# A change to a kernel

A Trainium2 kernel in raw Bass. Each change is traced through the code before it is run; then its result is given, and at the end why.

## The inputs

The reference program's inputs, by name, type and shape:

~~~text
L0_attn_x: float32 [8, 512, 128]
L0_attn_proj_mat: float32 [8, 128]
L0_attn_Wq: float32 [128, 128]
L0_attn_bq: float32 [128]
L0_attn_Wk: float32 [128, 128]
L0_attn_bk: float32 [128]
L0_attn_Wv: float32 [128, 128]
L0_attn_bv: float32 [128]
L0_attn_Wo: float32 [128, 128]
L0_attn_bo: float32 [128]
L0_ffn_W1: float32 [8, 128, 512]
L0_ffn_b1: float32 [8, 512]
L0_ffn_W2: float32 [8, 512, 128]
L0_ffn_b2: float32 [8, 128]
L0_ffn_Wr: float32 [128, 8]
L0_ffn_br: float32 [8]
~~~

## The kernel

This version passes the check below. Parts that the changes do not touch are left out, as marked.

~~~python
import math
from contextlib import ExitStack
import concourse.bass as bass
from concourse import mybir
F32 = mybir.dt.float32
U32 = mybir.dt.uint32
BF16 = mybir.dt.bfloat16
F32R = mybir.dt.float32r
F16 = mybir.dt.float16
ALU = mybir.AluOpType
ACT = mybir.ActivationFunctionType
AX = mybir.AxisListType
P = 128
BATCH, LEN = 8, 512
LT = LEN // P
TILES = BATCH * LT
HEADS, DH = 16, 8
HG = 4
G = HEADS // HG
PADH = P // G
FEAT = 128
PARTS = 2
SPL = PARTS * PARTS
BO_PARTS = 3
PADW = PADH + DH
STK = SPL * G * DH
EXP, HID, HT = 8, 512, 4
UC = 1024
UNITS = 2 * HG * G * LEN // UC
HALF = UNITS // 2
RING = 3
KV_STEP = [4, 5, 6, 7, 8, 9, 10, 11]
KV_LAST = [5, 5, 6, 7, 8, 9, 10, 11]
N_WLOADS = 12
N_SETUP = 5
BO_STEPS = 10
POOL_SQ = (1, 3, 8, 12)
ACT_SQ = (7, 9, 11, 14)
TURN = 1.0 / (2.0 * math.pi * math.sqrt(DH))
MAGIC = 12582912.0
TWO_PI = 6.2831850051879883
EPS = 1e-5
KV_SCALE = 1.0 / FEAT
MAGIC_LAST = 0.5 - 1.0 / 256
TOPK = 2
ROWS = BATCH * LEN
REGION = ROWS + P
XW = P + 3
N_TILES = 72
RUN = 71
UNROLL = 8
RING_X = UNROLL
QUAD = UNROLL // 2
AHEAD = 2
SEND_LAG = 3
AT_W1, AT_B2, AT_B1 = HID, 2 * HID, 2 * HID + P
WROW = AT_B1 + HT
W_RING = 4
NOW = WROW - AT_W1
EARLY_TILES = 40
EARLY_BATCHES = 6
BIAS_E = EXP // 2
ADDS_ON_DVE = (0, 1, 2, 3, 5, 15, 16, 24, 25, 26, 27, 28, 29, 30, 31, 32)
SENDS_AT = 24
READS_AT = 4
SUMS_ON_PE = (4, 6, 7)
LAST_CUT = 3
def slot(phase, u):
    return (UNITS * phase + u) % RING
DVE_SQ = tuple(u for u in range(UNITS) if u not in POOL_SQ + ACT_SQ)
def before(u, whose):
    return sum(x in whose for x in range(u))
def build(nc, x, proj, Wq, bq, Wk, bk, Wv, bv, Wo, bo, W1, b1, W2, b2, Wr, br,
          c_ident, c_negi, c_mask, c_iota, c_base, c_tile, c_tri, c_tok, c_pad, out):
    parts_dram = nc.dram_tensor("parts_dram", [BATCH, 2, HEADS, PARTS, PARTS, DH, LEN], F32).ap()
    routed_dram = nc.dram_tensor("routed_dram", [(EXP + 1) * REGION, XW], F32).ap()
    expert_dram = nc.dram_tensor("expert_dram", [TOPK * ROWS + N_TILES * P, P], F32).ap()
    x_rows = x.rearrange("b (p t) d -> b p t d", t=LT)
    out_rows = out.rearrange("b (p t) d -> b p t d", t=LT)
    ctx = ExitStack()
    with ctx:
        def sb(name, shape, dt=F32):
            return ctx.enter_context(nc.sbuf_tensor(name, shape, dt))
        def sem(name):
            return ctx.enter_context(nc.semaphore(name))
        ident = sb("ident", [P, P])
        negi = sb("negi", [P, P], F16)
        mask = sb("mask", [P, G])
        is_part = sb("is_part", [P, PARTS])
        w_raw = sb("w_raw", [P, 4, P])
        wo_perm = sb("wo_perm", [P, P])
        wT = sb("wT", [P, 3, P])
        woT = sb("woT", [P, P])
        bqk = sb("bqk", [2, P])
        bqk_t = sb("bqk_t", [P, 2])
        bv_raw = sb("bv_raw", [P, P])
        bv_bc = sb("bv_bc", [P, LT, P])
        bo_bc = sb("bo_bc", [P, P])
        pr = sb("pr", [STK, FEAT])
        pr_high = sb("pr_high", [STK, FEAT], F32R)
        pr_part = sb("pr_part", [STK, FEAT])
        proj_stk = sb("proj_stk", [STK, G, FEAT], F32R)
        wr_s = sb("wr_s", [P, EXP])
        br_bc = sb("br_bc", [P, EXP])
        iota = sb("iota", [P, EXP])
        base = sb("base", [P, EXP])
        base_0 = sb("base_0", [P, EXP])
        tile_no = sb("tile_no", [P, N_TILES])
        tri = sb("tri", [P, P], F16)
        ones_b = sb("ones_b", [P, P], F16)
        part_32 = sb("part_32", [P, 1])
        pad_rows = sb("pad_rows", [P, XW])
        rows_s = sb("rows_s", [P, LT, XW])
        ends_u = sb("ends_u", [P, EXP], U32)
        xr_T = sb("xr_T", [P, LEN])
        lg = sb("lg", [P, LT, EXP])
        top8 = sb("top8", [P, LT, EXP])
        idx8 = sb("idx8", [P, LT, EXP], U32)
        pick_no = sb("pick_no", [P, LT, TOPK])
        hot = sb("hot", [P, TOPK, LT, EXP])
        picks = sb("picks", [P, LT * EXP], F16)
        slot_m = sb("slot_m", [P, LT, EXP])
        slot_k = sb("slot_k", [P, TOPK, LT, EXP])
        slots = sb("slots", [P, TOPK, LT], U32)
        b1_raw = sb("b1_raw", [EXP * HT, P])
        b1_s = sb("b1_s", [P, EXP * HT])
        eps_t = sb("eps_t", [P, LT])
        half_t = sb("half_t", [P, LT])
        zero_t = sb("zero_t", [P, LT])
        warm = sb("warm", [P, LT])
        x_all = sb("x_all", [P, TILES, P])
        bias_b = sb("bias_b", [P, LEN])
        bo_3 = sb("bo_3", [2 * PADH + 1, P], BF16)
        ones_3 = sb("ones_3", [2 * PADH + 1, P], BF16)
        xT = sb("xT", [P, LEN])
        qk_f = sb("qk_f", [P, 2, LEN])
        parts = sb("parts", [P, 2, PARTS, LEN], F32R)
        stk = sb("stk", [STK, 2, HG, LEN], F32R)
        experts = sb("experts", [P, EXP, WROW])
        sel = sb("sel", [P, PARTS, STK], F32R)
        v_pad = sb("v_pad", [P, LT, G, HG * PADW])
        turns = sb("turns", [P, 2, UC], F16)
        feats = sb("feats", [P, HALF, 2, UC])
        kvT = sb("kvT", [P, 2, FEAT])
        x_sum = sb("x_sum", [P, 2, 2])
        bv_col = sb("bv_col", [P, 1])
        v_sum = sb("v_sum", [P, 1])
        c_raw = sb("c_raw", [P, 1])
        c_sum = sb("c_sum", [P, 1])
        kv_pad = sb("kv_pad", [P, 2, G, HG * PADW])
        outT = sb("outT", [P, LEN])
        y = sb("y", [P, LT, P])
        stats = sb("stats", [P, LT, 6])
# ... lines 154 to 161 left out
        fflat_early = HALF // 2 * 2 * UC
# ... lines 163 to 193 left out
        ang = ctx.enter_context(nc.psum_tensor("ang", [P, 3, UC], F32))
        misc = ctx.enter_context(nc.psum_tensor("misc", [P, 2, 512], F32))
# ... lines 196 to 243 left out
        def sum_parts(n):
            return (slice(0, LAST_CUT), slice(LAST_CUT, LT)) if n == BATCH - 1 else (slice(0, LT),)
# ... lines 246 to 258 left out
        def entries(engine, table, i, most):
            cols = table[0:1, i * UNROLL:(i + 1) * UNROLL] if isinstance(i, int) \
                else table[0:1, bass.ds(i * UNROLL, UNROLL)]
            return nc.values_load_multi_w_load_instructions(cols, engines=[engine], min_val=0, max_val=most)[1]
# ... lines 263 to 277 left out
        def _(sp):
            sp.dma_start(w_raw[:, 0, :], Wk).then_inc(s["k_in"], 16)
            sp.dma_start(w_raw[:, 1, :], Wq).then_inc(s["qv_in"], 16)
            sp.dma_start(pr[:, :], proj.unsqueeze(0).broadcast_to([G * SPL, DH, FEAT])).then_inc(s["proj_in"], 16)
# ... lines 282 to 294 left out
            def read(b, side, hg):
                hold(sp, "angles", UNITS, b, HALF * side + 2 * hg + 2 - UNITS)
                rows = parts_dram[b, side].rearrange("(a g) j i d n -> a (g j i d) n", a=HG)
                sp.dma_start(stk[:, side, hg, :].bitcast(F32), rows[hg]).then_inc(stk_in[side][hg], 16)
            def at_unit(b, u):
                hold(sp, "angles", UNITS, b, u + 1)
# ... lines 301 to 303 left out
            for side in range(2):
                write(0, side)
                for hg in range(HG):
                    if side or hg:
                        read(0, side, hg)
# ... lines 309 to 328 left out
            def second_side(b):
                for hg in range(HG):
                    at_unit(b, READS_AT + hg)
                    read(b, 1, hg)
                    if hg and b < BATCH - 1:
                        load_expert(3 * (b - 1) + hg - 1)
            def next_batch(b):
# ... lines 336 to 339 left out
                for hg in range(2, HG):
                    at_unit(b - 1, 10 + hg)
                    read(b, 0, hg)
# ... lines 343 to 349 left out
            rows = entries(mybir.EngineType.SP, tab_row, 0, (EXP + 1) * REGION - P)
# ... lines 351 to 358 left out
            for r in range(UNROLL):
                load_tile(0, r, rows[r])
            for i in range(1, N_TILES // UNROLL):
                if i == EARLY_TILES // UNROLL:
                    sp.wait_ge(s["pads_at"], 1)
                    ends = nc.values_load_multi_w_load_instructions(
                        ends_u[0:1, :], engines=[mybir.EngineType.SP], min_val=0, max_val=EXP * REGION - P)[1]
                    for end in ends:
                        sp.dma_start(routed_dram[bass.ds(end, P), :], pad_rows[:, :]).then_inc(s["pads_in"], 16)
                    sp.wait_ge(s["tab_ok"], 4)
                    sp.wait_ge(s["scattered"], 16 * TOPK * TILES)
                    sp.wait_ge(s["pads_in"], 16 * (EXP + 1))
                rows = entries(mybir.EngineType.SP, tab_row, i, (EXP + 1) * REGION - P)
                for r in range(UNROLL):
                    load_tile(i, r, rows[r])
            for r in range(UNROLL):
                sp.wait_ge(y_sem[r], 16 * ((RUN - r + UNROLL - 1) // UNROLL))
            back = expert_dram[0:TOPK * ROWS, :].rearrange("(k b p t) d -> b k p t d", k=TOPK, t=LT, p=P)
            for n in range(BATCH):
                for k in range(TOPK):
                    sp.dma_start(y_back[:, n, k, :, :], back[n, k]).then_inc(y_in_sem[n], 16)
            for n in range(BATCH):
                sp.wait_ge(s["fin_ok"], n + 1)
                if n == BATCH - 1:
                    sp.wait_ge(s["last_ok"], 1)
                sp.dma_start(out_rows[n], y_back[:, n, 1, :, :]).then_inc(s["stored"], 16)
            sp.wait_ge(s["stored"], 16 * BATCH)
        @block.tensor
        def _(pe):
            pe.wait_ge(s["k_in"], 32)
            pe.transpose(raw_bank[0][:, 0:P], w_raw[:, 0, :], ident[:, :])
            pe.wait_ge(s["bias_in"], 32)
            pe.transpose(raw_bank[0][:, P:P + 2], bqk[:, :], ident[0:2, 0:2]).then_inc(s["raw_T"], 1)
            def x_T(b, *free):
                pe.wait_ge(x_rows_in[b], 16)
                if free:
                    wait(pe, *free)
                for t in range(LT):
                    mm = pe.transpose(misc[:, 0, t * P:(t + 1) * P], x_of(b)[:, t, :], ident[:, :])
                mm.then_inc(s["xT_mm"], 1)
            def project(side, bank, b, *free):
                wait(pe, "xT_ev", 1, b, 1)
                wait(pe, *free)
                pe.matmul(misc[:, bank, :], wT[:, side, :], xT[:, :], start=True, stop=True)\
                    .then_inc(s["kq"[side] + "_mm"], 1)
            def v_product(b, bank, *free):
                wait(pe, *free)
                for t in range(LT):
                    mm = pe.matmul(misc[:, bank, t * P:(t + 1) * P], xT[:, t * P:(t + 1) * P], wT[:, 2, :],
                                   start=True, stop=True)
                mm.then_inc(s["v_mm"], 1)
            x_T(0)
            pe.wait_ge(s["qv_in"], 32)
            for i in (1, 2):
                mm = pe.transpose(raw_bank[1][:, (i - 1) * P:i * P], w_raw[:, i, :], ident[:, :])
            mm.then_inc(s["raw_T"], 1)
            project(0, 1, 0, "raw_ev", 0, 0, 1)
            project(1, 0, 0, "raw_ev", 0, 0, 2)
            pe.wait_ge(s["negi_in"], 16)
            def wo_turn():
                pe.wait_ge(s["pad_ok"], 1)
                pe.wait_ge(s["xT_ev"], 2)
                pe.transpose(misc[:, 0, 0:P], wo_perm[:, :], ident[:, :])
                pe.wait_ge(s["b1_in"], 16)
                pe.transpose(misc[:, 0, P:P + EXP * HT], b1_raw[:, :], ident[0:EXP * HT, 0:EXP * HT])\
                    .then_inc(s["raw_T"], 1)
            def first_heads(i):
                if i == 0:
                    pe.wait_ge(s["sel_ok"], 1)
                    pe.wait_ge(s["raw_ev"], 2)
                    pe.wait_ge(s["k_ev"], 1)
                else:
                    pe.wait_ge(s["split"], 1)
                mm = pe.matmul(sel_out, sel[:, i, :], parts[:, 0, i, :], start=(i == 0), stop=(i == PARTS - 1))
                if i == PARTS - 1:
                    mm.then_inc(s["sel_mm"], 1)
            def angles(b, ph, u):
                side, hg, half = u // HALF, u % HALF // 2, u % 2
                if b == 0 and u < 2:
                    pe.wait_ge(s["sel_ev"], u + 1)
                elif u == 0:
                    wait(pe, stk_in[0][0], 16, b, 0)
                elif half == 0:
                    wait(pe, stk_in[side][hg], 16, b, 16)
# ... lines 443 to 453 stand in the diff
                        rows = slice(g * PADH, (g + 1) * PADH)
                        mm = pe.matmul(a[:, t * 512:(t + 1) * 512], proj_stk[rows, g, :], stk[rows, 1, hg, :],
                                       start=True, stop=False, skip_group_check=True)
# ... lines 457 to 465 stand in the diff
                mm.then_inc(s["reduced"], 1)
            def squared(b, u):
                wait(pe, "sq_v", len(DVE_SQ), b, before(u + 1, DVE_SQ))
                wait(pe, "sq_p", len(POOL_SQ), b, before(u + 1, POOL_SQ))
                wait(pe, "sq_a", len(ACT_SQ), b, before(u + 1, ACT_SQ))
            def kv_product(b, u, *free):
                hg, half = u // 2, u % 2
                squared(b, u)
                if u == 0:
                    wait(pe, "v_ev", 1, b, 1)
                    wait(pe, *free)
                for t in range(2):
                    for g in range(G):
                        at = (t * G + g) * FEAT
                        mm = pe.matmul(misc[32 * g:32 * g + 32, 0, 0:2 * FEAT].rearrange("p (a m) -> p a m", a=2),
                                       v_pad[:, 2 * half + t, g, hg * PADH:(hg + 1) * PADH],
                                       feats[:, u, :, at:at + FEAT],
                                       start=(u == 0 and t == 0), stop=(u == HALF - 1 and t == 1),
                                       skip_group_check=True)
                mm.then_inc(s["kvT_mm"], 1)
            def v_total(b, *free):
                wait(pe, *free)
                pe.matmul(misc[:, 1, P:P + 2], wT[:, 2, :], x_sum[:, b % 2, :], start=True, stop=True,
                          skip_group_check=True).then_inc(s["v_sum_mm"], 1)
            def kv_turn(b):
                wait(pe, "kvT_ev", 1, b, 1)
                for a in range(2):
                    mm = pe.transpose(misc[:, 0, a * P:(a + 1) * P], kvT[:, a, :], ident[:, :])
                mm.then_inc(s["kv_mm"], 1)
            def out_product(b, hg, a, *free):
                u = HALF + 2 * hg
                if a == 0:
                    wait(pe, "sines", UNITS, b, u + 2)
                else:
                    squared(b, u + 1)
                if hg == 0 and a == 0:
                    wait(pe, "kv_ev", 1, b, 1)
                    wait(pe, *free)
                for g in range(G):
                    mm = pe.matmul(misc[32 * g:32 * g + 32, 1, :], kv_pad[:, a, g, hg * PADH:(hg + 1) * PADH],
                                   feats[:, 2 * hg + g // 2, a, (g % 2) * LEN:(g % 2 + 1) * LEN],
                                   start=(hg == 0 and a == 0), stop=(hg == HG - 1 and a == 1),
                                   skip_group_check=True)
                if a == 1:
                    mm.then_inc(s["out_mm"], 1)
            def wo_product(b):
                wait(pe, "out_ev", 1, b, 1)
                pe.wait_ge(s["bo_ok"], BO_STEPS)
                pe.matmul(misc[:, 1, :].rearrange("p (t d) -> p t d", t=LT), ones_3[:, :],
                          bo_3[:, :].unsqueeze(1).broadcast_to([2 * PADH + 1, LT, P]),
                          start=True, stop=False, skip_group_check=True)
                for t in range(LT):
                    mm = pe.matmul(misc[:, 1, t * P:(t + 1) * P], outT[:, t * P:(t + 1) * P], woT[:, :],
                                   start=False, stop=(t == LT - 1), skip_group_check=True)
                mm.then_inc(s["wo_mm"], 1)
            def rows_T(b, *free):
                wait(pe, "xn_ok", 1, b, 1)
                wait(pe, *free)
                for t in range(LT):
                    mm = pe.transpose(misc[:, 1, t * P:(t + 1) * P], rows_s[:, t, 0:P], ident[:, :])
                mm.then_inc(s["xr_mm"], 1)
            def logits(b, *free):
                wait(pe, "xr_ev", 1, b, 1)
                wait(pe, *free)
                for t in range(LT):
                    mm = pe.matmul(misc[:, 1, t * EXP:(t + 1) * EXP], xr_T[:, t * P:(t + 1) * P], wr_s[:, :],
                                   start=True, stop=True)
                mm.then_inc(s["lg_mm"], 1)
            def ranks(b, *free):
                wait(pe, "picked", 1, b, 1)
                wait(pe, *free)
                o = misc[:, 1, :]
                n = LT * EXP
                pe.matmul(o[:, 0:n], tri[:, :], picks[:, :], start=True, stop=False, skip_group_check=True)
                for t in range(1, LT):
                    pe.matmul(o[:, t * EXP:n], ones_b[:, :], picks[:, 0:n - t * EXP],
                              start=False, stop=False, skip_group_check=True)
                for t in range(LT):
                    mm = pe.matmul(o[:, n:n + EXP], ones_b[:, :], picks[:, t * EXP:(t + 1) * EXP],
                                   start=False, stop=(t == LT - 1), skip_group_check=True)
                mm.then_inc(s["rk_mm"], 1)
            def bias_partial(h, *free):
                pe.wait_ge(s["w2_in"], 16 * EXP)
                pe.wait_ge(s["b1_ok"], 1)
                wait(pe, *free)
                for x_e in range(h * BIAS_E, (h + 1) * BIAS_E):
                    at = (x_e % BIAS_E) * P
                    for j in range(HT):
                        b1_col = b1_s[:, x_e * HT + j:x_e * HT + j + 1]
                        mm = pe.matmul(misc[32 * j:32 * j + 32, 0, at:at + P], b1_col.broadcast_to([P, 32]),
                                       experts[:, x_e, j * P:(j + 1) * P],
                                       start=True, stop=True, skip_group_check=True)
                mm.then_inc(s["bp_mm"], 1)
            def bias_final(h, *free):
                pe.wait_ge(s["bp_ev"], h + 1)
                wait(pe, *free)
                pe.matmul(misc[:, 1, :], part_32[:, :].broadcast_to([P, P]), bias_part[h], start=True, stop=True)\
                    .then_inc(s["b2_mm"], 1)
            def body(b, ph):
                first = isinstance(b, int) and b == 0
                last = isinstance(b, int) and b == BATCH - 1
                for u in range(UNITS):
# ... lines 568 to 588 left out
                    for step in (k for k, at in enumerate(KV_LAST if last else KV_STEP) if at == u):
# ... lines 590 to 622 left out
            def x_turn(i, r):
                wait(pe, x_in_sem[r % RING_X], 16, i, 16 * (r // RING_X) + 16)
                wait(pe, "xT_e", UNROLL, i, r - 1)
                if i == 0 and r < 2:
                    pe.wait_ge(s["sines"], UNITS * BATCH - 1)
                pe.transpose(xT_bank[r % 2][:, 0:P], xg[:, r % RING_X, 0:P], ident[:, :]).then_inc(s["xT_t"], 1)
            def first_layer(i, r):
# ... lines 630 to 632 left out
                if i == 0 and r < 2:
                    pe.wait_ge(s["sines"], UNITS * BATCH)
                for j in range(HT):
                    mm = pe.matmul(h_bank[r % 2][:, j * P:(j + 1) * P], w_now[:, r % W_RING, j * P:(j + 1) * P],
                                   xgT[:, r % 2, :], start=True, stop=True)
                mm.then_inc(s["h_t"], 1)
            def second_layer(i, r, x_e):
                wait(pe, "h_e", UNROLL, i, r + 1)
                wait(pe, "y_e", UNROLL, i, r - 1)
                for j in range(HT):
                    mm = pe.matmul(y_bank[r % 2][:, 0:P], hidT[:, r % 2, j * P:(j + 1) * P],
                                   expert(x_e)[:, j * P:(j + 1) * P],
                                   start=(j == 0), stop=(j == HT - 1))
                mm.then_inc(s["y_t"], 1)
# ... lines 647 to 677 left out
            for n in SUMS_ON_PE:
                pe.wait_ge(y_in_sem[n], 32)
                for part in sum_parts(n):
                    for k in range(TOPK):
                        mm = pe.matmul(sum_at(n, part), ident[:, :],
                                       y_back[:, n, k, part, :].rearrange("p t d -> p (t d)"),
                                       start=(k == 0), stop=(k == TOPK - 1))
                mm.then_inc(s["sum_mm"], 1)
        @block.scalar
        def _(act):
# ... lines 688 to 700 left out
            def sines(b, ph, u):
                wait(act, "reduced", UNITS, b, u + 1)
                if u < HALF:
                    wait(act, "out_mm", HG, b, u // 2 + 1 - HG)
                else:
                    wait(act, "kvT_mm", HALF, b, u - HALF + 1)
                a = ang[:, slot(ph, u), :]
                f = feats[:, u % HALF, :, :]
                act.activation(f[:, 0, :], a, ACT.Sin, scale=TWO_PI)
                act.activation(f[:, 1, :], a, ACT.Sin, scale=TWO_PI / 2).then_inc(s["sines"], 1)
            def square(b, u):
                if u % UNITS not in ACT_SQ:
                    return
                wait(act, "sines", UNITS, b, u + 1)
                f = feats[:, u % HALF, 1, :]
# ... lines 716 to 736 left out
            for g in range(G):
                act.dma_start(bv_col[g * PADH:(g + 1) * PADH, :],
                              bv.rearrange("(a g d) -> g a d", a=HG, g=G)[g].unsqueeze(2)).then_inc(s["bv_in"], 16)
# ... lines 740 to 746 left out
            for half in range(2):
                at = slice(half * LEN // 2, (half + 1) * LEN // 2)
                act.activation(stk[:, 0, 0, at], sel_out[:, at], ACT.Copy).then_inc(s["sel_ev"], 1)
            def body(b, ph):
                first = isinstance(b, int) and b == 0
                last = isinstance(b, int) and b == BATCH - 1
                for u in range(UNITS):
# ... lines 754 to 778 left out
            def gates(i, q):
                at = slice(q * QUAD, (q + 1) * QUAD)
                wait(act, "gap_ok", TOPK, i, q + 1)
                wait(act, "y_e", UNROLL, i, (q - 1) * QUAD)
                act.activation(gate[:, at, :], gap[:, at, :], ACT.Sigmoid, scale=2.0).then_inc(s["gate_ok"], 1)
# ... lines 784 to 815 left out
        def _(dve):
# ... lines 817 to 833 left out
            heads = ident[:, 0:G * DH].rearrange("p (g d) -> p g d", g=G).unsqueeze(1)
            for i in range(PARTS):
                rows = sel[:, i, :].rearrange("p (g j i d) -> p i j g d", g=G, j=PARTS, i=PARTS)[:, i, :, :, :]
                ins = dve.tensor_copy(rows, over(heads, [P, PARTS, G, DH]))
# ... lines 838 to 844 left out
            dve.tensor_copy(wT[:, 2, :].rearrange("p (g a d) -> p g a d", a=HG, g=G),
                            raw_bank[1][:, P:2 * P].rearrange("p (a g d) -> p g a d", a=HG, g=G))\
# ... lines 847 to 852 left out
            dve.tensor_reduce(mask[:, :], ident[:, :].rearrange("p (g r) -> p g r", g=G), AX.X, ALU.add)
            by_part = ident[:, :].rearrange("p (g j r) -> p j g r", g=G, j=PARTS)
# ... lines 855 to 861 left out
            block = [STK, G, FEAT]
            chain(dve.tensor_tensor(proj_stk[:, :, :], over(pr_part[:, :].unsqueeze(1), block),
# ... lines 864 to 867 left out
            def late_setup():
                dve.wait_ge(s["late_in"], 16 * 3)
                dve.wait_ge(s["bv_in"], 16 * G)
                dve.tensor_scalar(bv_col[:, :], bv_col[:, :], -2.0 * LEN * KV_SCALE, None, ALU.mult)\
                    .then_inc(s["bv_ok"], 1)
                dve.tensor_copy(wo_perm[:, :].rearrange("p (g a d) -> p g a d", a=HG, g=G),
                                w_raw[:, 3, :].rearrange("p (a g d) -> p g a d", a=HG, g=G)).then_inc(s["pad_ok"], 1)
                for t in range(LT):
                    dve.tensor_scalar(bv_bc[:, t, :].rearrange("p (g a d) -> p g a d", a=HG, g=G),
                                      bv_raw[:, :].rearrange("p (a g d) -> p g a d", a=HG, g=G), KV_SCALE, None,
                                      ALU.mult).then_inc(s["consts"], 1)
            def round_turns(b, ph, u):
                wait(dve, "angles", UNITS, b, u + 1)
                wait(dve, "reduced", UNITS, b, u - 1)
                dve.tensor_scalar(turns[:, u % 2, :], ang[:, slot(ph, u), :], MAGIC, -MAGIC, ALU.add, ALU.add)\
                    .then_inc(s["rounded"], 1)
            def square(b, u):
                if u % UNITS not in DVE_SQ:
                    return
                wait(dve, "sines", UNITS, b, u + 1)
                f = feats[:, u % HALF, 1, :]
# ... lines 889 to 894 left out
            def kvT_evac(b):
                wait(dve, "kvT_mm", HALF, b, HALF)
                wait(dve, "v_sum_ok", 1, b, 1)
                dve.tensor_scalar(kvT[:, 1, :], misc[:, 0, FEAT:2 * FEAT], 4.0, v_sum[:, :], ALU.mult, ALU.add)
                dve.tensor_copy(kvT[:, 0, :], misc[:, 0, 0:FEAT]).then_inc(s["kvT_ev"], 1)
# ... lines 900 to 1006 left out
            late = (slice(None), slice(0, late_n))
# ... lines 1008 to 1033 left out
            def body(b, ph):
                first = isinstance(b, int) and b == 0
                last = isinstance(b, int) and b == BATCH - 1
                for u in range(UNITS):
# ... lines 1038 to 1091 left out
            def targets(i, q):
                at = slice(q * QUAD, (q + 1) * QUAD)
                now = 2 * QUAD * i + q * QUAD
                cols = (lambda v: v[:, now:now + QUAD].unsqueeze(2)) if isinstance(now, int) \
# ... lines 1096 to 1100 left out
                dve.tensor_tensor(first_pick[:, at, :], xg[:, at, P:P + 1], cols(e_w), ALU.is_equal)
                dve.scalar_tensor_tensor(out=spare[:, at, :], in0=xg[:, at, P:P + 1], scalar=0.0, in1=cols(spare_f),
                                         op0=ALU.is_lt, op1=ALU.mult).then_inc(s["pick1"], 1)
                wait(dve, "pick1", TOPK, i, q + 1)
                dve.scalar_tensor_tensor(out=gap[:, at, :], in0=first_pick[:, at, :], scalar=-0.5,
                                         in1=xg[:, at, P + 2:XW], op0=ALU.add, op1=ALU.mult).then_inc(s["gap_ok"], 1)
                wait(dve, "gap_ok", TOPK, i, q + 1)
                dve.scalar_tensor_tensor(out=first_pick[:, at, :], in0=first_pick[:, at, :], scalar=-float(ROWS),
                                         in1=xg[:, at, P + 1:P + 2], op0=ALU.mult, op1=ALU.add)\
                    .then_inc(s["pick2"], 1)
                wait(dve, "pick2", TOPK, i, q + 1)
                to = slice(at.start + i % 2 * UNROLL, at.stop + i % 2 * UNROLL)
                dve.tensor_tensor(y_at[:, to, :], first_pick[:, at, :], spare[:, at, :], ALU.add)\
# ... lines 1114 to 1175 left out
        def _(pool):
            pool.memset(v_pad[:, :, :, :], 0.0).then_inc(s["v_zero"], 1)
            pool.memset(kv_pad[:, :, :, :], 0.0).then_inc(s["v_zero"], 1)
            def square(b, u):
                if u % UNITS not in POOL_SQ:
                    return
                wait(pool, "sines", UNITS, b, u + 1)
                f = feats[:, u % HALF, 1, :]
# ... lines 1184 to 1209 left out
            def bo_parts():
                mid, low = slice(PADH, 2 * PADH), slice(2 * PADH, 2 * PADH + 1)
                some = slice(0, 2 * PADH + 1)
                bo_step(pool.memset(ones_3[:, :], 0.0))
                for row in range(BO_PARTS):
                    bo_step(pool.memset(ones_3[row * PADH:row * PADH + 1, :], 1.0))
# ... lines 1216 to 1270 left out
            def body(b, ph):
                first = isinstance(b, int) and b == 0
                last = isinstance(b, int) and b == BATCH - 1
                for u in range(UNITS):
# ... lines 1275 to 1314 left out
            def send_rows(b, k, tiles=range(LT)):
                hold(pool, "slots_ok", 1, b, 1)
                hold(pool, "meta", 1, b, 1)
                for t in tiles:
# ... lines 1319 to 1360 left out
def constants():
# ... lines 1362 to 1366 left out
    tok = np.zeros((P, LT, 2), np.float32)
    tok[:, :, 1] = ROWS - LEN + np.arange(LT) * P + np.arange(P)[:, None]
# ... lines 1369 to 1371 left out
    return [np.eye(P, dtype=np.float32), -np.eye(P, dtype=np.float16), mask,
            np.arange(EXP, dtype=np.float32), np.arange(EXP, dtype=np.float32) * REGION,
            np.arange(N_TILES, dtype=np.float32), tri, tok, pad]
# ... lines 1375 to 1390 left out
~~~

## The check

Each version is built for the chip and then run in the instruction-level simulator with its race detector on. The run must end, and the outputs must be finite and agree with the reference within bounds. A version can fail by a data race, a semaphore race, a deadlock, NaN or inf, wrong values, a read of memory that it has not written, or a refusal by the build. The simulator fills memory that was never written with NaN and refuses most reads of bytes that still belong to an earlier tile. The race detector takes semaphore waits and drains, with what follows from them, as order. Queue order serves between TensorE's matmuls and transposes, except in the row-tile case below; on another engine it does not order a compute instruction's write after an earlier compute instruction's read, whatever the distance. It also counts as data races, when nothing orders them, two engines on one PSUM bank and 32-partition quadrant, reads included; two matmuls from different row tiles of one tiling mode into one bank and quadrant; and two Pool instructions in which different Q7 cores both read or both write the same 16 partitions, the cores being counted from each operand's start partition. A wait on an engine's compute instruction covers its earlier compute instructions. Most reads of SBUF or PSUM bytes last written under another tensor's name are refused, padding included.

## Change 1, to the kernel above

~~~diff
--- before.py
+++ after.py
@@ -443,11 +443,12 @@
                 wait(pe, "sines", UNITS, b, u - RING + 1)
                 a = ang[:, slot(ph, u), :]
                 if side == 0:
-                    for t in range(2):
+                    for g, t in [(0, 0), (0, 1)] + [(g, t) for t in range(2) for g in range(1, G)]:
                         tok = (2 * half + t) * P
-                        mm = pe.matmul(a[:, t * 512:(t + 1) * 512], stk[:, 0, hg, tok:tok + P],
-                                       proj_stk[:, :, :].rearrange("p g m -> p (g m)"),
-                                       start=True, stop=False, skip_group_check=True)
+                        rows = slice(g * PADH, (g + 1) * PADH)
+                        at = (t * G + g) * FEAT
+                        mm = pe.matmul(a[:, at:at + FEAT], stk[rows, 0, hg, tok:tok + P], proj_stk[rows, g, :],
+                                       start=(g == 0), stop=False, skip_group_check=True)
                 else:
                     for t in range(2):
                         g = 2 * half + t
@@ -457,9 +458,8 @@
                 mm.then_inc(s["angles"], 1)
             def reduce_turns(b, ph, u):
                 wait(pe, "rounded", UNITS, b, u + 1)
-                tiles = [slice(32 * i, 32 * i + 32) for i in range(G)] if HALF <= u < UNITS - 1 else [slice(0, P)]
                 for t in range(2):
-                    for cols in tiles:
+                    for cols in [slice(32 * i, 32 * i + 32) for i in range(G)]:
                         mm = pe.matmul(ang[cols, slot(ph, u), t * 512:(t + 1) * 512], negi[:, cols],
                                        turns[:, u % 2, t * 512:(t + 1) * 512], start=False, stop=True,
                                        skip_group_check=True)
~~~

### Trace

1. The diff in order.
 - Hunk 1, `angles`, side 0: one K=128 matmul per `t` (N=512) becomes four matmuls per `t`, over `rows = slice(g*PADH, (g+1)*PADH)`. Each has N=128 at column `at = (t*G+g)*FEAT` of `ang[:, slot, :]`, with `start=(g == 0)`. The order is (0,0), (0,1), then g=1..3 for t=0, then g=1..3 for t=1.
 - Hunk 2, `reduce_turns`: the `tiles` choice goes. Every unit now uses four column tiles `[32i:32i+32]`, where u<8 and u=15 used the whole width.
 - No wait, increment or buffer is added or removed.

2. Constants. G=4, PADH=128/4=32, FEAT=128, STK=4·4·8=128, UC=1024, UNITS=2·4·4·512/1024=16, HALF=8. `ang` is [128, 3, 1024] fp32, so a slot is 4 KiB, which is two PSUM banks. Columns 0..511 are the first bank and 512..1023 the second.

3. Addresses for b=0, u=0 (side 0, hg 0, half 0, tok 0 or 128).
 - (g0,t0) writes columns 0..127 and (g0,t1) writes 512..639.
 - (g1,t0) writes 128..255, (g2,t0) 256..383, (g3,t0) 384..511.
 - (g1..3,t1) write 640..1023.
 All 1024 columns are covered once, with the layout t·512 + g·128 that the former flattened `p (g m)` operand gave. A middle unit, u=5, has hg=2, half=1, tok=256 or 384. The last side 0 unit, u=7, has hg=3, half=1. The columns repeat in their own slots.

4. Do the values still come out? The operands `stk[rows, 0, hg, tok:tok+P]` and `proj_stk[rows, g, :]` have 32 matching partitions, K=32, M=128, N=128. `proj_stk` is [STK, G, FEAT], built with G as a separate axis, and side 1 already multiplies only group g's rows by `proj_stk[rows, g, :]`. The lines of the mask product are partly left out. If the other rows are zero there, as the old single product requires to keep the heads apart, the sum is unchanged.

5. Do the start flags lose data? (g0,t0) clears the written-bits of the first bank and (g0,t1) those of the second. Each comes first in its bank. Groups 1..3 use start=False on other columns whose bits are clear, so they overwrite. The flags are sound if the writes land in issue order.

6. Which array tiles are used? Rows 0:32, 32:64, 64:96 and 96:128 start at partitions 0, 32, 64 and 96, so the matmuls sit in row tiles 0 to 3 of the 32-row by 128-column mode. Each output starts at PSUM partition 0 and covers all four quadrants.

7. Is anything ordering (g0,t0) and (g1,t0)? The first writes columns 0..127 and the second 128..255 of the same bank, on the same quadrants. Between them is only (g0,t1), also from row tile 0. No wait stands inside the loop, and the only increment is `mm.then_inc(s["angles"], 1)` after it. Queue order does not serve across row tiles under the check. The Trainium skill's PSUM page says different row tiles may not write one bank at once; a collision gives an error or wrong sums, and software must synchronise them. Disjoint columns do not help, since the conflict is per bank and quadrant. (g1,t0), (g2,t0) and (g3,t0) follow each other directly, so three adjacent pairs conflict even without the interleaving. The suspicion stands.

8. Does the side 1 code meet the same rule? There g=2·half+t, and each `t` writes its own bank: row tile 0 the first and row tile 1 the second. A bank's next user in that slot comes three units later, behind `wait(pe, "sines", UNITS, b, u - RING + 1)`. Side 1 therefore never has two row tiles unordered in one bank.

9. `reduce_turns`. `negi[:, cols]` has K=128, M=32, output partitions `cols`. Its product is minus `turns` on rows `cols`, the same values as the full-width product. All four share one row tile and are different column tiles in different quadrants, which may use a bank together. start=False accumulates onto bits set by the angles product. The wait on `rounded` >= u+1 keeps VectorE's read ahead, and ScalarE waits on `reduced`, which the last matmul increments. This hunk closes.

10. Legality. All partition starts are multiples of 32, each output is 128 fp32 inside one bank, and F32R operands of 32 rows already occur on side 1. No new name or space appears, and the semaphore counts are unchanged, so neither a hang nor a semaphore race arises.

11. Forecast. The only fault found is step 7. It occurs on every schedule, already at b=0, u=0, as unordered writes from different row tiles into one bank and quadrant. The forecast is a reported data race.

Verdict before the run: it fails with a data race (chance of passing: 4 in 100).

### Result

The version failed with a data race.

~~~text
PsumBankConflict: PSUM bank conflict (core 0): PE WRITE(ang) and the earlier PE WRITE(ang) both use PSUM bank 0, partitions 0-31, and nothing orders them: the earlier instruction is PE instruction #17 and engine PE is only synchronized with PE instructions through #16. PSUM collision: two Tensor Engine matmuls from different row tiles (stationary operands at SBUF partitions 0 and 32, tiling mode 32x128) write the same PSUM bank quadrant (partitions 0-127 and 0-127) without ordering. The PE array runs different row tiles of one tiling mode concurrently; on trn2 this is NRT error 1004 (PSUM_COLLISION) at 4 or more fp32 columns per matmul and silently wrong sums at 1-2 columns.
Prior Instruction I-1758 :  PE Matmult wait:S[sel_ev]>=1 out=[dt.float32@ang_set:[[3072, 128], [1, 128]]] in=[dt.float32r@proj_stk_set:[[512, 32], [1, 128]], dt.float32r@stk_set:[[4096, 32], [1, 128]]] start_tensor_calc=True stop_tensor_calc=False tile_size=(32, 128) tile_position=(0, 0) 
Current Instruction I-1760 :  PE Matmult out=[dt.float32@ang_set+128:[[3072, 128], [1, 128]]] in=[dt.float32r@proj_stk_set+16512:[[512, 32], [1, 128]], dt.float32r@stk_set+131072:[[4096, 32], [1, 128]]] start_tensor_calc=False stop_tensor_calc=False tile_size=(32, 128) tile_position=(32, 0) 
~~~

## Trying a fix

Step 7 found this: I-1758 is (g0,t0), tile position (0, 0), and I-1760 is (g1,t0), tile position (32, 0), at `ang_set+128`, bank 0. A repair must give each bank one row tile; pairing two groups with all four token tiles per unit does so.

~~~diff
--- before.py
+++ after.py
@@ -436,5 +436,5 @@
                 side, hg, half = u // HALF, u % HALF // 2, u % 2
                 if b == 0 and u < 2:
-                    pe.wait_ge(s["sel_ev"], u + 1)
+                    pe.wait_ge(s["sel_ev"], 2)
                 elif u == 0:
                     wait(pe, stk_in[0][0], 16, b, 0)
@@ -444,10 +444,10 @@
                 a = ang[:, slot(ph, u), :]
                 if side == 0:
-                    for g, t in [(0, 0), (0, 1)] + [(g, t) for t in range(2) for g in range(1, G)]:
-                        tok = (2 * half + t) * P
+                    for g, t in [(2 * half + j, t) for j in range(2) for t in range(LT)]:
+                        tok = t * P
                         rows = slice(g * PADH, (g + 1) * PADH)
-                        at = (t * G + g) * FEAT
+                        at = (g % 2 * LT + t) * FEAT
                         mm = pe.matmul(a[:, at:at + FEAT], stk[rows, 0, hg, tok:tok + P], proj_stk[rows, g, :],
-                                       start=(g == 0), stop=False, skip_group_check=True)
+                                       start=(t == 0), stop=False, skip_group_check=True)
                 else:
                     for t in range(2):
@@ -475,11 +475,11 @@
                     wait(pe, "v_ev", 1, b, 1)
                     wait(pe, *free)
-                for t in range(2):
-                    for g in range(G):
-                        at = (t * G + g) * FEAT
+                for t in range(LT):
+                    for g in (2 * half, 2 * half + 1):
+                        at = (g % 2 * LT + t) * FEAT
                         mm = pe.matmul(misc[32 * g:32 * g + 32, 0, 0:2 * FEAT].rearrange("p (a m) -> p a m", a=2),
-                                       v_pad[:, 2 * half + t, g, hg * PADH:(hg + 1) * PADH],
+                                       v_pad[:, t, g, hg * PADH:(hg + 1) * PADH],
                                        feats[:, u, :, at:at + FEAT],
-                                       start=(u == 0 and t == 0), stop=(u == HALF - 1 and t == 1),
+                                       start=(u < 2 and t == 0), stop=(u >= HALF - 2 and t == LT - 1),
                                        skip_group_check=True)
                 mm.then_inc(s["kvT_mm"], 1)
~~~

Each bank of a unit now takes one row tile, its first matmul clearing the bits, and the wait on `sines` orders the next user. `kv_product` follows the new layout; quadrants 2 and 3 start at u=1. Unit 0 reads all tokens, hence `sel_ev` 2, reached without any unit. Every count stays. The remaining risk is a left-out line that relies on the old token split, for example one that refills `v_pad` early; that looks unlikely. Chance of passing: 86 in 100.

The patched version passed the check.

The run confirms that `angles` no longer has two row tiles unordered in one bank; the patched version was not run on a chip. It cures the fault and keeps the K=32 products. It gives up the overlap of unit 0 with the second `sel_ev` copy. "A repair must give each bank one row tile" is too strong: a semaphore wait between the row tiles would also serve. Hunk 2 was not tested alone.

## Why change 1 failed

The rule that decides is in both the message and the Trainium skill's PSUM page: TensorE queue order does not order writes from different row tiles of one tiling mode into one bank and quadrant. A chip would be harmed: at this width it raises error 1004. On side 0 the passing kernel used one K=128 matmul per bank, so no second row tile existed there.

The trace in hindsight. Step 7 decided it, with the reported pair and the right rule.
- Step 7, "three adjacent pairs conflict": (g1,t0), (g2,t0), (g3,t0) form two adjacent pairs; t=1 adds two more.
- Step 8, "row tile 0 the first and row tile 1 the second": that holds for half=0. With `g = 2 * half + t`, half=1 uses row tiles 2 and 3. Its conclusion stands.
- Step 8, "A bank's next user in that slot comes three units later": `round_turns` reads it and `reduce_turns` of the same unit writes it, after the wait on `rounded`. The next `angles` write is the one three units later.
- Step 10, "each output is 128 fp32 inside one bank": that holds for hunk 1. Each output of `reduce_turns` is 512 fp32, one whole bank, as before the change, so the build's rule is still kept.

Step 4 rested partly on left-out lines for the zeros outside each head group, and the result of the failing run reports only the race, not a comparison of values. The patched version uses the same 32-row products and its values agree with the reference. It also keeps the four column tiles of step 9, so the simulator accepts them there.

To carry over. When matmuls of one tiling mode use different row tiles, as after a split by contraction rows, list for each PSUM bank and quadrant which row tiles write it and what wait lies between them. Disjoint columns and issue order do not separate them.
